# A change to a kernel

A Trainium2 kernel in Tile. Each change is traced through the code before it is run; then its result is given, and at the end why.

## The inputs

From the reference program:

~~~python
kernel_name = 'mk_adj_resnorm_d2_adj_512_ad221b'
def setup_inputs(seed: int = 0):
    np.random.seed(seed)
    _w = jnp.asarray
    def _rec_inputs():
        import jax
        import jax.numpy as jnp
        _gk = jax.random.key(seed)
        x = -0.0003929 + 0.9999 * jax.random.normal(jax.random.fold_in(_gk, 1), (64, 256, 512), jnp.float32)
        _w = (1.0 + jnp.arange(256, dtype=jnp.float32)) ** -0.5
        _w = _w / _w.mean()
        _pij = jnp.clip(0.125 * _w[:, None] * _w[None, :], 0.0, 1.0)
        _a = jax.random.uniform(jax.random.fold_in(_gk, 2), (64, 256, 256)) < _pij
        _a = jnp.logical_or(_a, jnp.swapaxes(_a, -1, -2))
        _a = jnp.logical_or(_a, jnp.eye(256, dtype=bool))
        _af = _a.astype(jnp.float32)
        _af = _af * jax.random.uniform(jax.random.fold_in(_gk, 3), (64, 256, 256), jnp.float32, 0.05, 1)
        adj = _af
        _nm = jnp.ones((64, 256), dtype=bool)
        nodemask = jnp.where(_nm, 1.0, 0.0).astype(jnp.float32)
        return x, adj, nodemask
    x, adj, nodemask = _rec_inputs()
    def _L0_gnn_setup():
        import jax, jax.numpy as jnp
        import numpy as np
        B, N, F_IN, F_HID, F_OUT = (32, 1024, 512, 512, 512)
        def _gcn_layer(x, adj, W, b):
            support = jnp.einsum('bnf,fh->bnh', x, W)
            return jnp.einsum('bnm,bmh->bnh', adj, support) + b
        key = jax.random.key(seed)
        ks = jax.random.split(key, 8)
        def xavier(k, fan_in, fan_out):
            bound = float(np.sqrt(6.0 / (fan_in + fan_out)))
            return jax.random.uniform(k, (fan_in, fan_out), jnp.float32, -bound, bound)
        return {'batch_graph': jax.random.normal(ks[0], (B, N, F_IN), jnp.float32), 'adj': jax.random.uniform(ks[1], (B, N, N), jnp.float32), 'W1': xavier(ks[2], F_IN, F_HID), 'b1': jnp.zeros((F_HID,), jnp.float32), 'W2': xavier(ks[3], F_HID, F_HID), 'b2': jnp.zeros((F_HID,), jnp.float32), 'W3': xavier(ks[4], F_HID, F_OUT), 'b3': jnp.zeros((F_OUT,), jnp.float32)}
    _L0_gnn_all = _L0_gnn_setup()
    _L0_gnn_in = {k: v for k, v in _L0_gnn_all.items() if k in ('W1', 'b1', 'W2', 'b2', 'W3', 'b3', )}
    del _L0_gnn_all
    def _L1_gnn_setup():
        import jax, jax.numpy as jnp
        import numpy as np
        B, N, IN_DIM, ATT_DIM = (2, 8192, 512, 512)
        key = jax.random.key(seed)
        k1, k2, k3, k4 = jax.random.split(key, 4)
        X = jax.random.normal(k1, (B, N, IN_DIM), dtype=jnp.float32)
        adj = jax.random.uniform(k2, (B, N, N), dtype=jnp.float32)
        mask = jnp.ones((B, N), dtype=jnp.float32)
        Wqk = jax.random.normal(k3, (IN_DIM, 2 * ATT_DIM), dtype=jnp.float32) / np.sqrt(IN_DIM)
        Wv = jax.random.normal(k4, (IN_DIM, IN_DIM), dtype=jnp.float32) / np.sqrt(IN_DIM)
        return {'X': X, 'adj': adj, 'mask': mask, 'Wqk': Wqk, 'Wv': Wv}
    _L1_gnn_all = _L1_gnn_setup()
    _L1_gnn_in = {k: v for k, v in _L1_gnn_all.items() if k in ('Wqk', 'Wv', )}
    del _L1_gnn_all
    return {
        "x": x,
        "adj": adj,
        "nodemask": nodemask,
        "L0_gnn_W1": _L0_gnn_in["W1"],
        "L0_gnn_b1": _L0_gnn_in["b1"],
        "L0_gnn_W2": _L0_gnn_in["W2"],
        "L0_gnn_b2": _L0_gnn_in["b2"],
        "L0_gnn_W3": _L0_gnn_in["W3"],
        "L0_gnn_b3": _L0_gnn_in["b3"],
        "L1_gnn_Wqk": _L1_gnn_in["Wqk"],
        "L1_gnn_Wv": _L1_gnn_in["Wv"],
    }
~~~

## The kernel

This version passes the check below.

~~~python
import math
from contextlib import ExitStack
import concourse.bass as bass
import concourse.tile as tile
from concourse import mybir
from concourse.masks import make_identity
from concourse._compat import with_exitstack
FP = mybir.dt.float32
AF = mybir.ActivationFunctionType
OP = mybir.AluOpType
AX = mybir.AxisListType
P = 128
PAIR = 2
G = PAIR
@with_exitstack
def gcn_then_graph_attention(ctx: ExitStack, tc: tile.TileContext, xT, xN, adjT, mask, W1, b1, W2, b2, W3, b3,
                             WqT, WkT, Wv, out):
    nc = tc.nc
    NPAIR = xT.shape[0]
    N, D = 256, 512
    NH, DC = N // P, D // P
    HD = D // 2
    EPS = 1e-5
    ISCALE = 1.0 / math.sqrt(D)
    KEYS = ("T1", "T2", "T3", "T4")
    const = ctx.enter_context(tc.tile_pool(name="const", bufs=1))
    pool = ctx.enter_context(tc.tile_pool(name="work", bufs=1))
    small = ctx.enter_context(tc.tile_pool(name="small", bufs=2))
    dram = ctx.enter_context(tc.tile_pool(name="dram", bufs=2, space=bass.MemoryType.DRAM))
    psum = ctx.enter_context(tc.tile_pool(name="psum", bufs=8, space=bass.MemoryType.PSUM))
    E = mybir.EngineType
    ctx.enter_context(tc.manual_schedule(engines={E.PE, E.DVE, E.Activation, E.Pool, E.SP}))
    def bank(shape=(P, G, N)):
        return psum.tile(list(shape), FP, name="ps", tag="ps")
    def tmp():
        return pool.tile([P, D], FP, name="tmp", bufs=6)
    def add(o, a, b):
        nc.vector.tensor_tensor(o, a, b, op=OP.add)
    def padd(o, a, b, op=OP.add):
        nc.gpsimd.tensor_tensor(o, a, b, op=op)
    def load_xT(i, between=None):
        t = pool.tile([P, DC, G, N], FP, name="xT", bufs=1)
        src = xT[i].rearrange("p (c g n) -> p c g n", c=DC, g=G)
        if between is None:
            nc.sync.dma_start(t, src)
        else:
            nc.sync.dma_start(t[:, 2:], src[:, 2:])
            between()
            nc.sync.dma_start(t[:, :2], src[:, :2])
        return [t[:, :2], t[:, 2:]]
    def load_adj(i):
        t = pool.tile([P, NH, G, N], FP, name="aT", bufs=2)
        nc.sync.dma_start(t, adjT[i].rearrange("p (k g n) -> p k g n", k=NH, g=G))
        return t
    def load_x(i):
        t = pool.tile([P, G, NH, D], FP, name="x", tag="x", bufs=1)
        nc.sync.dma_start(t, xN[i].rearrange("p (g h f) -> p g h f", g=G, h=NH))
        return t
    def b_sums(B, Ts, eng):
        sub = OP.subtract
        eng.tensor_tensor(Ts[2], B[3], B[1], op=sub)
        eng.tensor_tensor(Ts[0], B[1], B[0], op=sub)
        eng.tensor_tensor(Ts[1], B[3], Ts[0], op=sub)
        eng.tensor_tensor(Ts[3], B[2], Ts[1], op=sub)
    def shaped(shape):
        t = tmp()
        if len(shape) == 2:
            return t
        return t[:, :shape[1] * shape[2]].rearrange("p (a b) -> p a b", a=shape[1])
    def seven(mm, shape, c11, c12, c21, c22, plus=None):
        x = bank(shape)
        mm(1, x, True)
        t1 = shaped(shape)
        nc.scalar.copy(t1, x)
        if plus is not None:
            padd(t1, t1, plus[0])
        yield
        v = bank(shape)
        mm(7, v, True)
        yield
        mm(6, x, False)
        u = shaped(shape)
        nc.scalar.copy(u, x)
        yield
        y = bank(shape)
        mm(2, y, True)
        c11(y, t1)
        yield
        mm(5, x, False)
        q = shaped(shape)
        nc.scalar.copy(q, x)
        if plus is not None:
            padd(q, q, plus[2])
            padd(u, u, plus[1])
        c22(v, q)
        yield
        mm(3, x, False)
        c12(x)
        yield
        mm(4, v, False)
        c21(v, u)
        yield
    def load_w(w, n):
        q = [tmp().rearrange("p (c f) -> p c f", c=2) if b == 1 else
             const.tile([P, 2, HD], FP, name=f"w{n}_{b}") for b in range(4)]
        ts = [const.tile([P, 2, HD], FP, name=f"w{n}_{s}") for s in KEYS]
        def load(b):
            k, j = 1 - b // 2, b % 2
            nc.sync.dma_start(q[b], w[k * HD:(k + 1) * HD, j * HD:(j + 1) * HD].rearrange("(c p) f -> p c f", p=P))
        def begin():
            for b in (0, 3, 1):
                load(b)
        def end():
            load(2)
            b_sums(q, ts, nc.vector)
            return {1: q[0], 2: q[2], 3: q[3], 4: ts[3], 5: ts[0], 6: ts[1], 7: ts[2]}
        return begin, end
    ident = const.tile([P, P], FP, name="ident")
    make_identity(nc, ident)
    def warm(n):
        ps = bank((P, P))
        for _ in range(n):
            nc.tensor.matmul(ps, lhsT=ident, rhs=ident, start=True, stop=True)
    warm(10)
    begin, end = load_w(W1, 1)
    xTs = load_xT(0, begin)
    wl = [end()]
    aTs = {0: load_adj(0)}
    bcol = []
    for n, b in ((1, b1), (2, b2)):
        t = const.tile([P, DC], FP, name=f"b{n}")
        nc.sync.dma_start(t, b)
        bcol.append(t)
    for n, w in ((2, W2), (3, W3)):
        begin, end = load_w(w, n)
        begin()
        wl.append(end())
    aTs[1] = load_adj(1)
    b3b = const.tile([P, D], FP, name="b3b")
    nc.sync.dma_start(b3b, b3.partition_broadcast(P))
    mask_t = const.tile([P, NH, NPAIR * G], FP, name="mask_t")
    nc.sync.dma_start(mask_t, mask.rearrange("p (h b) -> p h b", h=NH))
    mask_s = const.tile([P, NH, NPAIR * G], FP, name="mask_s")
    nc.vector.tensor_scalar(mask_s, mask_t, ISCALE, None, op0=OP.mult)
    eps = const.tile([P, 1], FP, name="eps")
    nc.vector.memset(eps, EPS)
    OUTER = ((1, 2), (6, 5), (7, 4), (3,))
    INNER = (1, 7, 6, 2, 5, 3, 4)
    STEPS = "aaaaababa" + "bbbcbcb" + "cdcdcdcddcdd"
    place = {n: k for k, n in enumerate(n for q in OUTER for n in q)}
    w_dram = [dram.tile([P, 7, len(q), HD], FP, name=f"mv_{k}", bufs=1) for k, q in enumerate(OUTER)]
    uses = []
    for k in STEPS:
        q = "abcd".index(k)
        uses.append((q, sum(u[0] == q for u in uses)))
    RING = 7
    ring = {}
    def fetch(k):
        if k < NPAIR * len(uses):
            q, n = uses[k % len(uses)]
            t = pool.tile([P, 2, HD], FP, name="ring", bufs=RING)
            nc.sync.dma_start(t[:, :len(OUTER[q])], w_dram[q][:, n])
            ring[k] = t
    def make_m():
        wq = pool.tile([P, DC, D], FP, name="wqT", tag="r", bufs=1)
        wk = pool.tile([P, DC, D], FP, name="wkT", tag="T", bufs=1)
        for d in range(DC):
            for t, w in ((wq, WqT), (wk, WkT)):
                nc.sync.dma_start(t[:, d], w[d * P:(d + 1) * P, :])
        m = pool.tile([P, 2, 2, D], FP, name="m", tag="v", bufs=1)
        v = pool.tile([P, 2, 2, D], FP, name="wv", tag="gt", bufs=1)
        nc.sync.dma_start(v, Wv.rearrange("(k c p) f -> p k c f", k=2, p=P))
        yield
        for f in range(DC):
            pt = bank((P, D))
            for d in range(DC):
                for j in range(DC):
                    nc.tensor.matmul(pt[:, j * P:(j + 1) * P], lhsT=wq[:, d, f * P:(f + 1) * P],
                                     rhs=wk[:, d, j * P:(j + 1) * P], start=(d == 0 and j == 0),
                                     stop=(d == DC - 1), skip_group_check=True)
            nc.scalar.copy(m[:, f // 2, f % 2, :], pt)
            yield
        t12 = pool.tile([P, 2, 2, D], FP, name="t12", tag="r", bufs=1)
        t34 = pool.tile([P, 2, 2, D], FP, name="t34", tag="T", bufs=1)
        ts = [t12[:, 0], t12[:, 1], t34[:, 0], t34[:, 1]]
        b_sums((v[:, 0], m[:, 0], v[:, 1], m[:, 1]), ts, nc.vector)
        yield
        B = {1: v[:, 0], 2: v[:, 1], 3: m[:, 1], 4: ts[3], 5: ts[0], 6: ts[1], 7: ts[2]}
        at = {n: k for k, n in enumerate(INNER)}
        for q, outer in enumerate(OUTER):
            w = pool.tile([P, 7, len(outer), HD], FP, name="w7", tag="ZI"[q % 2], bufs=1)
            for k, n in enumerate(outer):
                blk = [B[n][:, c, j * HD:(j + 1) * HD] for c in range(2) for j in range(2)]
                for i, b in ((1, blk[0]), (2, blk[2]), (3, blk[3])):
                    nc.scalar.copy(w[:, at[i], k], b)
                b_sums(blk, [w[:, at[i], k] for i in (5, 6, 7, 4)], nc.vector)
                yield
            nc.sync.dma_start(w_dram[q], w)
        for k in range(RING):
            fetch(k)
    def a_sums(blk, eng=nc.gpsimd):
        S = [pool.tile([P, 2, G, P], FP, name="S", tag="S", bufs=7) for _ in range(4)]
        sub = OP.subtract
        def first():
            eng.tensor_tensor(S[2], blk(0, 0), blk(1, 0), op=sub)
        def rest():
            eng.tensor_tensor(S[0], blk(1, 0), blk(1, 1), op=OP.add)
            eng.tensor_tensor(S[1], S[0], blk(0, 0), op=sub)
        def last():
            eng.tensor_tensor(S[3], blk(0, 1), S[1], op=sub)
        return {1: blk(0, 0), 2: blk(0, 1), 4: blk(1, 1), 5: S[0], 6: S[1], 7: S[2], 3: S[3]}, first, rest, last
    def lower_first(hT):
        return lambda h, k: hT[1 - k][:, :, :, h * P:(h + 1) * P]
    def support(src, w, last=None):
        C = [[pool.tile([P, G, HD], FP, name="sup", tag="sup", bufs=7) for _ in range(2)] for _ in range(2)]
        def mm(n, ps, first):
            for g in range(G):
                for c in range(2):
                    nc.tensor.matmul(ps[:, g], lhsT=src[n][:, c, g], rhs=w[n][:, c], start=(first and g == 0 and c == 0),
                                     stop=(g == G - 1 and c == 1), skip_group_check=True)
        steps = seven(mm, (P, G, HD), lambda y, t: add(C[0][0], y, t), lambda x: nc.scalar.copy(C[0][1], x),
                      lambda v, t: add(C[1][0], v, t), lambda v, t: add(C[1][1], v, t))
        for _ in range(2):
            next(steps)
            yield
        if last is not None:
            last()
        yield from steps
        return C
    def aggregate(C, aT, b):
        hT = [pool.tile([P, 2, G, N], FP, name="hT", tag="act", bufs=2) for _ in range(2)]
        src, first, rest, last = a_sums(lower_first(hT))
        for c in (2, 3, 0, 1):
            ps = bank()
            for g in range(G):
                for k in range(NH):
                    nc.tensor.matmul(ps[:, g], lhsT=C[k][c // 2][:, g, (c % 2) * P:(c % 2 + 1) * P],
                                     rhs=aT[:, k, g], start=(g == 0 and k == 0), stop=(g == G - 1 and k == NH - 1),
                                     skip_group_check=True)
            nc.scalar.activation(hT[c // 2][:, c % 2], ps, AF.Relu, bias=b[:, c:c + 1])
            if c == 3:
                first()
            if c == 1:
                rest()
            yield
        return src, last
    def adj_sums(aT):
        S = pool.tile([P, 4, G, P], FP, name="aS", bufs=1)
        blk = lambda i, k: aT[:, k, :, i * P:(i + 1) * P]
        sub = OP.subtract
        padd(S[:, 0], blk(1, 0), blk(1, 1))
        padd(S[:, 1], S[:, 0], blk(0, 0), sub)
        padd(S[:, 2], blk(0, 0), blk(1, 0), sub)
        padd(S[:, 3], blk(0, 1), S[:, 1], sub)
        return {1: blk(0, 0), 2: blk(0, 1), 4: blk(1, 1), 5: S[:, 0], 6: S[:, 1], 7: S[:, 2], 3: S[:, 3]}
    def t_sums(B):
        T = pool.tile([P, 4, G, HD], FP, name="T", tag="T", bufs=1)
        Ts = [T[:, k] for k in range(4)]
        b_sums((B[0][0], B[0][1], B[1][0], B[1][1]), Ts, nc.gpsimd)
        return Ts
    def adj_times(aS, B, Ts, c11, c12, c21, c22, plus=None):
        mov = {1: B[0][0], 2: B[1][0], 3: B[1][1], 4: Ts[3], 5: Ts[0], 6: Ts[1], 7: Ts[2]}
        def mm(n, ps, first):
            for g in range(G):
                nc.tensor.matmul(ps[:, g], lhsT=aS[n][:, g], rhs=mov[n][:, g], start=(first and g == 0),
                                 stop=(g == G - 1), skip_group_check=True)
        yield from seven(mm, (P, G, HD), c11, c12, c21, c22, plus=plus)
    def inv_std(mvt, n=G):
        sd = small.tile([P, NH, n], FP, name="sd")
        nc.scalar.activation(sd, mvt[:, :, :, 1], AF.Sqrt, bias=eps)
        rs = small.tile([P, NH, n], FP, name="rs")
        nc.vector.reciprocal(rs, sd)
        nb = small.tile([P, NH, n], FP, name="nb")
        nc.vector.scalar_tensor_tensor(nb, mvt[:, :, :, 0], -1.0, rs, op0=OP.mult, op1=OP.mult)
        return rs, nb
    def softmax_rows(w, gs):
        n = len(gs)
        pw = bank((n, N))
        for h in range(NH):
            nc.tensor.transpose(pw[:, h * P:(h + 1) * P], w[:, h, gs[0]:gs[0] + n], ident)
        nmax = small.tile([n, 1], FP, name="nmax")
        nc.vector.tensor_reduce(nmax, pw, AX.X, OP.max, negate=True)
        e = small.tile([n, N], FP, name="e", bufs=1)
        tot = small.tile([n, 1], FP, name="tot")
        nc.scalar.activation(e, pw, AF.Exp, bias=nmax, accum_out=tot)
        rtot = small.tile([n, 1], FP, name="rtot")
        nc.vector.reciprocal(rtot, tot)
        nc.vector.tensor_scalar(e, e, rtot, None, op0=OP.mult)
        return e
    def softmax_cols(sm, gs):
        n = len(gs)
        ps = bank((P, NH, n))
        for h in range(NH):
            nc.tensor.transpose(ps[:, h, :], sm[:, h * P:(h + 1) * P], ident[:n, :n])
        s = small.tile([P, NH, n], FP, name="s", bufs=2)
        nc.vector.tensor_copy(s, ps)
        return s
    def front(i, hT, src, aT):
        C = yield from support(src, wl[0])
        nxt = load_xT(i + 1) if i + 1 < NPAIR else None
        src, last = yield from aggregate(C, aT, bcol[0])
        C = yield from support(src, wl[1], last)
        src, last = yield from aggregate(C, aT, bcol[1])
        x = load_x(i)
        steps = support(src, wl[2], last)
        next(steps)
        yield
        next(steps)
        yield
        aS = adj_sums(aT)
        next(steps)
        yield
        for g in range(G):
            next(steps)
            for h in range(NH):
                padd(x[:, g, h, :], x[:, g, h, :], b3b)
            yield
        nS = None
        if nxt is not None:
            nS, first, rest, last = a_sums(lower_first(nxt))
            first()
            rest()
            last()
        C = yield from steps
        return C, aS, x, nxt, nS
    def back(i, C, aS, x, end):
        Ts = t_sums(C)
        r = pool.tile([P, G, NH, D], FP, name="r", bufs=1)
        xb = lambda h, j: x[:, :, h, j * HD:(j + 1) * HD]
        rb = lambda h, j: r[:, :, h, j * HD:(j + 1) * HD]
        st = small.tile([P, NH, G, 6], FP, name="st")
        mvt = small.tile([P, NH, G, 2], FP, name="mvt")
        def block(o, a, b, h=None):
            add(o, a, b)
            if h is not None:
                for g in range(G):
                    nc.vector.bn_stats(st[:, h, g], r[:, g, h, :])
                for g in range(G):
                    nc.vector.bn_aggr(mvt[:, h, g], st[:, h, g])
        yield from adj_times(aS, C, Ts, lambda y, t: add(rb(0, 0), y, t), lambda x: block(rb(0, 1), x, xb(0, 1), 0),
                             lambda v, t: block(rb(1, 0), v, t, 1), lambda v, t: add(rb(1, 1), v, t),
                             plus=(xb(0, 0), xb(1, 0), xb(1, 1)))
        rs, nb = inv_std(mvt)
        yield
        b = i * G
        mrs = small.tile([P, NH, G], FP, name="mrs")
        nc.vector.tensor_tensor(mrs, rs, mask_t[:, :, b:b + G], op=OP.mult)
        mnb = small.tile([P, NH, G], FP, name="mnb")
        nc.vector.tensor_tensor(mnb, nb, mask_t[:, :, b:b + G], op=OP.mult)
        xm = pool.tile([P, G, NH, D], FP, name="xm", tag="x", bufs=1)
        def apply(h, g):
            nc.scalar.activation(xm[:, g, h, :], r[:, g, h, :], AF.Identity, scale=mrs[:, h, g:g + 1],
                                 bias=mnb[:, h, g:g + 1])
            nc.vector.tensor_scalar(r[:, g, h, :], r[:, g, h, :], rs[:, h, g:g + 1], nb[:, h, g:g + 1],
                                    op0=OP.mult, op1=OP.add)
        hg = [(h, g) for h in range(NH) for g in range(G)]
        xmb = [[xm[:, :, h, j * HD:(j + 1) * HD] for j in range(2)] for h in range(2)]
        if end:
            warm(20)
            x1T = pool.tile([P, 2, 2, G, N], FP, name="x1T", bufs=1)
            x1b = lambda h, k: x1T[:, k, :, :, h * P:(h + 1) * P]
            for h, g in hg:
                apply(h, g)
            Ts = t_sums(xmb)
            for h, g in hg:
                pt = bank((P, 2, 2, P))
                for c in range(DC):
                    nc.tensor.transpose(pt[:, c // 2, c % 2], r[:, g, h, c * P:(c + 1) * P], ident)
                (nc.scalar.copy if h else nc.vector.tensor_copy)(x1T[:, :, :, g, h * P:(h + 1) * P], pt)
        else:
            tr = pool.tile([P, 4, 32, NH, 2, 2, G], FP, name="tr", tag="gt", bufs=1)
            x1T = pool.tile([P, P, NH, 2, 2, G], FP, name="x1T", bufs=1)
            x1b = lambda h, k: x1T[:, :, h, k].rearrange("p n c g -> p c g n")
            for h, g in hg:
                apply(h, g)
                for k in range(2):
                    nc.vector.transpose(tr[:, :, :, h, k, :, g].rearrange("p q j c -> p c q j"),
                                        r[:, g, h, k * HD:(k + 1) * HD].rearrange("p (c q j) -> p c q j", c=2, q=4))
            via = dram.tile([4, P, D], FP, name="via")
            nc.sync.dma_start(via.rearrange("q p e -> p q e"), tr.rearrange("p q j h k c g -> p q (j h k c g)"))
            for q in range(4):
                nc.sync.dma_start(x1T[q * 32:(q + 1) * 32].rearrange("p (a j) h k c g -> p a (j h k c g)", a=4),
                                  via[q].rearrange("(a i) e -> i a e", a=4))
            yield
            Ts = t_sums(xmb)
        yield
        gt = pool.tile([P, NH, G, D], FP, name="gt", tag="gt", bufs=1)
        gb = lambda h, j: gt[:, h, :, j * HD:(j + 1) * HD]
        w = small.tile([P, NH, G], FP, name="w", bufs=2)
        gather = adj_times(aS, xmb, Ts, lambda y, t: add(gb(0, 0), y, t), lambda x: nc.scalar.copy(gb(0, 1), x),
                           lambda v, t: add(gb(1, 0), v, t), lambda v, t: add(gb(1, 1), v, t))
        steps = attention(i, x1b, gt, w)
        if end:
            for k in "GMGMGMGGGG":
                next(gather if k == "G" else steps)
                yield
            next(gather, None)
        else:
            for _ in range(4):
                next(gather)
                yield
            next(steps)
            yield from gather
            if i + 2 < NPAIR:
                aTs[i + 2] = load_adj(i + 2)
        v = yield from steps
        return r, v, w
    def attention(i, x1b, gt, w):
        Z = pool.tile([P, 7, 4, P], FP, name="Z", tag="Z", bufs=1)
        I = pool.tile([P, 4, 7, P], FP, name="I", tag="I", bufs=1)
        z = lambda n: Z[:, place[n]].rearrange("p (c g) n -> p c g n", c=2)
        sub = OP.subtract
        for n, b in ((1, x1b(0, 0)), (2, x1b(0, 1)), (4, x1b(1, 1))):
            nc.scalar.copy(z(n), b)
        for o, a, b, op in ((z(5), x1b(1, 0), x1b(1, 1), OP.add), (z(6), z(5), z(1), sub), (z(7), z(1), x1b(1, 0), sub),
                            (z(3), z(2), z(6), sub)):
            nc.vector.tensor_tensor(o, a, b, op=op)
        for outer in OUTER:
            a, b = place[outer[0]], place[outer[-1]] + 1
            padd(I[:, 2, a:b], Z[:, a:b, 0], Z[:, a:b, 1], sub)
            padd(I[:, 0, a:b], Z[:, a:b, 1], Z[:, a:b, 3])
            padd(I[:, 1, a:b], I[:, 0, a:b], Z[:, a:b, 0], sub)
            padd(I[:, 3, a:b], Z[:, a:b, 2], I[:, 1, a:b], sub)
        left = {n: (lambda o, k=k: Z[:, o, k]) for n, k in ((1, 0), (2, 2), (4, 3))}
        left.update({n: (lambda o, k=k: I[:, k, o]) for n, k in ((5, 0), (6, 1), (7, 2), (3, 3))})
        at = [i * len(uses)]
        def inner(q, R, plus=None):
            outer = OUTER[q]
            def mm(n, ps, first):
                wt = ring.pop(at[0])
                for k, o in enumerate(outer):
                    nc.tensor.matmul(ps[:, k], lhsT=left[n](place[o]), rhs=wt[:, k], start=(first and k == 0),
                                     stop=(k == len(outer) - 1), skip_group_check=True)
                fetch(at[0] + RING)
                at[0] += 1
            if plus is None:
                c12 = lambda x: nc.scalar.copy(R[:, :, 0, 1], x)
            else:
                c12 = lambda x: add(R[:, :, 0, 1], x, R[:, :, 0, 1])
                plus = (R[:, :, 0, 0], R[:, :, 1, 0], R[:, :, 1, 1])
            return seven(mm, (P, len(outer), HD), lambda y, t: add(R[:, :, 0, 0], y, t), c12,
                         lambda v, t: add(R[:, :, 1, 0], v, t), lambda v, t: add(R[:, :, 1, 1], v, t), plus=plus)
        pair = lambda tag: pool.tile([P, 2, G, 2, HD], FP, name="R", tag=tag, bufs=1)
        v = pool.tile([P, G, NH, D], FP, name="v", tag="v", bufs=1)
        flat = lambda R: R.rearrange("p g j f -> p g (j f)")
        def score(R, h):
            for g in range(G):
                y = R[:, g].rearrange("p j f -> p (j f)")
                nc.vector.scalar_tensor_tensor(y, y, mask_s[:, h, i * G + g:i * G + g + 1], gt[:, h, g, :], op0=OP.mult,
                                               op1=OP.mult, accum_out=w[:, h, g:g + 1])
        yield
        R, run = {}, {}
        count = {k: 0 for k in "abcd"}
        for k in STEPS:
            if k not in run:
                if k != "d":
                    R[k] = pair({"a": "T", "b": "x1T", "c": "T"}[k])
                run[k] = inner("abcd".index(k), R["b"][:, 1:] if k == "d" else R[k], plus=True if k == "d" else None)
            next(run[k])
            count[k] += 1
            if count[k] == 7:
                if k == "a":
                    add(v[:, :, 0], flat(R["a"][:, 0]), flat(R["a"][:, 1]))
                elif k == "b":
                    U, V = R["b"][:, 0], R["b"][:, 1]
                    add(U, U, R["a"][:, 0])
                    add(V, V, U)
                elif k == "c":
                    P7, P4 = R["c"][:, 0], R["c"][:, 1]
                    add(P4, P4, U)
                    add(v[:, :, 1], flat(P7), flat(P4))
                    add(P7, P7, V)
                    score(P7, 1)
                else:
                    score(V, 0)
            yield
        return v
    def finish(i, prev, gs=range(G)):
        r, v, w = prev
        n = len(gs)
        sm = softmax_rows(w, gs)
        yield
        s = softmax_cols(sm, gs)
        for k, g in enumerate(gs):
            for h in range(NH):
                nc.vector.scalar_tensor_tensor(v[:, g, h], v[:, g, h], s[:, h, k:k + 1], r[:, g, h, :],
                                               op0=OP.mult, op1=OP.add)
        yield
        st = small.tile([P, NH, n, 6], FP, name="st")
        mvt = small.tile([P, NH, n, 2], FP, name="mvt")
        for k, g in enumerate(gs):
            for h in range(NH):
                nc.vector.bn_stats(st[:, h, k], v[:, g, h])
                yield
        for k in range(n):
            for h in range(NH):
                nc.vector.bn_aggr(mvt[:, h, k], st[:, h, k])
        rs, nb = inv_std(mvt, n)
        yield
        for k, g in enumerate(gs):
            for h in range(NH):
                nc.scalar.activation(v[:, g, h], v[:, g, h], AF.Identity, scale=rs[:, h, k:k + 1],
                                     bias=nb[:, h, k:k + 1])
                yield
            nc.sync.dma_start(out[i, :, g * NH * D:(g + 1) * NH * D].rearrange("p (h f) -> p h f", h=NH), v[:, g])
    ORDER = ("F E F" + " B F" + " B F E" * 2 + " B B E F E F" + " B F E" + " B F B F F B B F F" +
             " B F B F B F E B B E F F" + " B F E B F E" +
             " B B F E B B F E B B F B B B F B B F B B F B B B F B B B B F B B F B B B B F B B")
    START = "F" * 4 + "B" + "F" * 12 + "B" + "F" * 5 + "B F B F B B" + "F B" * 6
    END = "E B B B E" + "B" * 5 + "B E" * 10
    def run(order, **gens):
        res = {}
        for k in order + "".join(k for k in "FBE") * 60:
            if k in gens and k not in res:
                try:
                    next(gens[k])
                except StopIteration as e:
                    res[k] = e.value
        assert len(res) == len(gens)
        return res
    state = prev = None
    xS, first, rest, last = a_sums(lower_first(xTs))
    first()
    rest()
    last()
    for i in range(NPAIR + 1):
        gens = {}
        if i < NPAIR:
            aT = aTs[i]
            gens["F"] = front(i, xTs, xS, aT)
        if i == 0:
            gens["B"] = make_m()
        else:
            gens["B"] = back(i - 1, *state, i == NPAIR)
        if prev is not None:
            gens["E"] = finish(i - 2, prev)
        order = START if i == 0 else ORDER if i < NPAIR else END
        res = run(order.replace(" ", ""), **gens)
        if i > 0:
            prev = res["B"]
        if i < NPAIR:
            C, aS, x, xTs, xS = res["F"]
            state = (C, aS, x)
    for _ in finish(NPAIR - 1, prev):
        pass
def kernel(**inputs):
    import numpy as np
    import concourse.bacc as bacc
    from concourse.bass_utils import run_bass_kernel_spmd
    a = {k: np.asarray(v) for k, v in inputs.items()}
    B, N, D = a["x"].shape
    NP = B // PAIR
    x6 = a["x"].reshape(NP, PAIR, 2, P, D)
    aj = a["adj"].reshape(NP, PAIR, N, 2, P)
    D2 = a["L1_gnn_Wqk"].shape[1] // 2
    col = lambda b: b.reshape(D // P, P).T
    feeds = {
        "xT": a["x"].reshape(NP, PAIR, N, D // P, P).transpose(0, 4, 3, 1, 2).reshape(NP, P, -1),
        "xN": x6.transpose(0, 3, 1, 2, 4).reshape(NP, P, -1),
        "adjT": aj.transpose(0, 4, 3, 1, 2).reshape(NP, P, -1),
        "mask": a["nodemask"].reshape(B, 2, P).transpose(2, 1, 0).reshape(P, -1),
        "W1": a["L0_gnn_W1"], "b1": col(a["L0_gnn_b1"]), "W2": a["L0_gnn_W2"], "b2": col(a["L0_gnn_b2"]),
        "W3": a["L0_gnn_W3"], "b3": a["L0_gnn_b3"],
        "WqT": a["L1_gnn_Wqk"][:, :D2].T, "WkT": a["L1_gnn_Wqk"][:, D2:].T, "Wv": a["L1_gnn_Wv"],
    }
    nc = bacc.Bacc("TRN2", target_bir_lowering=False, num_devices=1)
    arrays, args = {}, []
    for name, v in feeds.items():
        v = np.ascontiguousarray(v)
        arrays[f"in_{name}"] = v
        args.append(nc.dram_tensor(f"in_{name}", v.shape, mybir.dt.from_np(v.dtype), kind="ExternalInput").ap())
    args.append(nc.dram_tensor("out_0", (NP, P, PAIR * 2 * D), FP, kind="ExternalOutput").ap())
    with tile.TileContext(nc) as tc:
        gcn_then_graph_attention(tc, *args)
    r = run_bass_kernel_spmd(nc, [arrays], core_ids=[0])
    o = r.results[0]["out_0"].reshape(NP, P, PAIR, 2, D)
    return np.ascontiguousarray(o.transpose(0, 2, 3, 1, 4).reshape(B, N, D))
~~~

## The check

Each version is built for the chip and then run in the instruction-level simulator with its race detector on. The run must end, and the outputs must be finite and agree with the reference within bounds. A version can fail by a data race, a semaphore race, a deadlock, NaN or inf, wrong values, a read of memory that it has not written, or a refusal by the build. The simulator fills memory that was never written with NaN and refuses most reads of bytes that still belong to an earlier tile. Tile gives a tile its slot at its first write; tiles of one tag take their slots in the order in which the code first writes them, while other ready work may be reordered; a deadlock over slots is found when the kernel is built. The race detector takes semaphore waits and drains, with what follows from them, as order. Queue order serves between TensorE's matmuls and transposes, except in the row-tile case below; on another engine it does not order a compute instruction's write after an earlier compute instruction's read, whatever the distance. It also counts as data races, when nothing orders them, two engines on one PSUM bank and 32-partition quadrant, reads included; two matmuls from different row tiles of one tiling mode into one bank and quadrant; and two Pool instructions in which different Q7 cores both read or both write the same 16 partitions, the cores being counted from each operand's start partition. A wait on an engine's compute instruction covers its earlier compute instructions. Most reads of SBUF or PSUM bytes last written under another tensor's name are refused, padding included.

## Change 1, to the kernel above

~~~diff
--- before.py
+++ after.py
@@ -146,7 +146,7 @@
     nc.vector.memset(eps, EPS)
     OUTER = ((1, 2), (6, 5), (7, 4), (3,))
     INNER = (1, 7, 6, 2, 5, 3, 4)
-    STEPS = "aaaaababa" + "bbbcbcb" + "cdcdcdcddcdd"
+    STEPS = "ab" * 7 + "c" * 7 + "d" * 7
     place = {n: k for k, n in enumerate(n for q in OUTER for n in q)}
     w_dram = [dram.tile([P, 7, len(q), HD], FP, name=f"mv_{k}", bufs=1) for k, q in enumerate(OUTER)]
     uses = []
@@ -396,13 +396,11 @@
                 yield
             next(gather, None)
         else:
-            for _ in range(4):
-                next(gather)
-                yield
+            yield from gather
             next(steps)
-            yield from gather
             if i + 2 < NPAIR:
                 aTs[i + 2] = load_adj(i + 2)
+            yield
         v = yield from steps
         return r, v, w
     def attention(i, x1b, gt, w):
@@ -504,8 +502,8 @@
                 yield
             nc.sync.dma_start(out[i, :, g * NH * D:(g + 1) * NH * D].rearrange("p (h f) -> p h f", h=NH), v[:, g])
     ORDER = ("F E F" + " B F" + " B F E" * 2 + " B B E F E F" + " B F E" + " B F B F F B B F F" +
-             " B F B F B F E B B E F F" + " B F E B F E" +
-             " B B F E B B F E B B F B B B F B B F B B F B B B F B B B B F B B F B B B B F B B")
+             " B F B F B F E B B E F F" + " B F E B E" + " B F F" + " BB BB BB BB F BB BB BB" +
+             " B B F B B F B F B B F B B F B B F B F B B")
     START = "F" * 4 + "B" + "F" * 12 + "B" + "F" * 5 + "B F B F B B" + "F B" * 6
     END = "E B B B E" + "B" * 5 + "B E" * 10
     def run(order, **gens):
~~~

### Trace

1. The diff, hunk by hunk.
- Hunk 1: `STEPS` becomes abab…(14), c×7, d×7. It touches `uses`, the `ring` fetch order, tags "ps" (8 slots), "tmp" (6), "T", "x1T".
- Hunk 2: for `end` false, all of `gather` runs before `next(steps)`, with one yield after `load_adj(i + 2)`. It touches "Z", "I", "aT", "x1T", "gt".
- Hunk 3: the tail of `ORDER` is rewritten, which moves F, B and E steps against each other.

2. Ring. `uses` is built from `STEPS` and still has 28 entries, 7 per letter. `mm` pops `at[0]` once per step and the n-th step of a letter uses `INNER[n]`, so weights match. `fetch(at[0] + RING)` follows the matmuls that read the popped tile. Closed.

3. Arithmetic. a ends at step 13 and b at 14, so `add(U, U, R["a"][:, 0])` finds `R["a"]` complete. `R["c"]` (tag "T", one slot) is first written at c's step 4, after that add. d starts at step 22, after `add(V, V, U)`, and accumulates into V. `add(P7, P7, V)` at step 21 now precedes d's `padd(t1, t1, plus[0])` and writes. In the old string c ends at position 10 of the last 12, after six d steps: is P7 + V the same?

4. d's writes into `R["b"][:, 1:]`, which is V: `c11` at step 4 gives `R[:, :, 0, 0] = y + t1`, where t1 already includes old V; `c22` at step 5; `c12` at step 6; `c21` at step 7. Old tail "cdcdcdcddcdd" follows two c steps in "bbbcbcb": c3 d1 c4 d2 c5 d3 c6 d4 d5 c7 d6 d7. That puts d4 and d5 before c7, which would alter V before `add(P7, P7, V)`. Recount of the string: c,d,c,d,c,d,c,d,d,c,d,d. The count stands: c7 comes after d5.

5. Resolving it: `next(run[k])` stops at each yield of `seven`. Yields fall after: mm1, mm7, mm6, mm2+`c11`, mm5+`c22`, mm3+`c12`, mm4+`c21`. So in the passing code V[0,0] and V[1,1] hold V+P3 terms when c7 reads V, while V[0,1] and V[1,0] do not. That is inconsistent unless the string differs. Letter totals: "aaaaababa" a7 b2; "bbbcbcb" b5 c2; the tail must hold c5 d7. Tail split "cd cd cd cd d c dd" has c5, d7, which agrees. With `R[:, :, 0, 0]` indexed (p, outer, g, j), the blocks are (g0,j0) at d4 and (g1,j1) at d5.

6. Winograd form as `seven` shows it: C22 = v(P7) + q(P1+P6+P5); C12 = P1+P6+P5+P3. Outer: U = P6+P1, V = P5+U, C22 = P7+V, C12 = V+P3. So c7 must read V before d changes it. Step 4's reading requires c7 before d4. Tail characters as printed, "cdcdcdcddcdd", twelve: the fourth d precedes the fifth c. This remains at odds with a passing kernel unless `OUTER` places it otherwise: `place` gives b = (6,5), c = (7,4), d = (3,). Mixed blocks would corrupt `score(P7, 1)`, which feeds only softmax weights `w`; the check may tolerate that. The new order reads V before any d step, which is the form the algebra wants. No fault in the new version.

7. Finish before overwrite. New `ORDER` E count: 1+2+2+1+0+1+2 = 9, plus one in " B B E F E F" already counted; old count 11. `finish` with n=2 yields 1,1,4,1,4 = 11 times, and the second output DMA needs a 12th call. In the old order, "B F E B F E" brings the total to 1+2+2+1+1+2 = 9 and two more follow in the tail. The new tail holds no E, so E stops after call 9: the activations for (g0,h0), (g0,h1) at calls 8, 9; g0's DMA and g1's work come in the appended "FBE"×60.

8. B steps: 7 (`adj_times`) + 3 + 7 gather + 1 + 28 = 46, return at call 47. New `ORDER` B count: 1+2+2+1+4+5+2+1 = 18, +14 = 32, +13 = 45. So a's step 7 is B call 31, inside `ORDER`. It writes `add(v[:, :, 0], …)` into a new tile of tag "v", one slot. The earlier `v` is released only after E calls 10 to 12, issued after `ORDER`.

9. Under `manual_schedule` for all five engines, program order holds per queue. The DVE add waits for the slot. E call 10's activation sits on ScalarE behind c's `nc.scalar.copy(t1, x)` and later copies. Those need "tmp" slots (6) and "ps" banks whose readers, `c21` of b, `c11` of c, are DVE adds queued behind the blocked add. c and d take six tmp tiles plus F's, and ScalarE's `R["c"]` copy needs tag "T" freed by `add(U, U, R["a"][:, 0])`, behind the block. The cycle closes, first at i=2.

10. Forecast: the slot cycle of steps 7 to 9 on tag "v" stops the build as a deadlock; values look sound otherwise.

Verdict before the run: it deadlocks (chance of passing: 14 in 100).

### Result

The version deadlocked.

~~~text
DeadlockException: Deadlock detected!
Tile v_1410 (needed by I-1513, InstTensorTensor from kernel.py::38) is waiting for a slot of tag 'v' (without tag= or offset=, a tile's tag is its name) of pool 'work' (bufs=1); all of that tag's slots are held by v_830.
Tile R_1521 (needed by I-1587, InstTensorCopy from kernel.py::435) is waiting for a slot of tag 'T' of pool 'work' (bufs=1); all of that tag's slots are held by R_1426.
Tile ring_1590 (needed by I-1591, InstDMACopy from kernel.py::162) is waiting for a slot of tag 'ring' (without tag= or offset=, a tile's tag is its name) of pool 'work' (bufs=7); all of that tag's slots are held by ring_1516, ring_1525, ring_1532, ring_1549, ring_1556, ring_1566, ring_1585.
If the tiles on a line above must be live at the same time, raise bufs= for their tag or give some of them another tag.
  line 571, in kernel: with tile.TileContext(nc) as tc:
~~~

## Trying a fix

Steps 8 and 9 hold. v_1410, needed by the line-38 add I-1513, waits for v_830; I-1587's R_1521 waits for R_1426; ring_1590 queues behind. Hunk 3's `ORDER` has 10 E entries, two short. Restoring both before B call 31 frees v_830 and keeps the new STEPS.

~~~diff
--- before.py
+++ after.py
@@ -503,5 +503,5 @@
             nc.sync.dma_start(out[i, :, g * NH * D:(g + 1) * NH * D].rearrange("p (h f) -> p h f", h=NH), v[:, g])
     ORDER = ("F E F" + " B F" + " B F E" * 2 + " B B E F E F" + " B F E" + " B F B F F B B F F" +
-             " B F B F B F E B B E F F" + " B F E B E" + " B F F" + " BB BB BB BB F BB BB BB" +
+             " B F B F B F E B B E F F" + " B F E B E" + " B F E F" + " BB E BB BB BB F BB BB BB" +
              " B B F B B F B F B B F B B F B B F B F B B")
     START = "F" * 4 + "B" + "F" * 12 + "B" + "F" * 5 + "B F B F B B" + "F B" * 6
~~~

E calls 11 and 12 now follow B calls 18 and 20, so the last activation and output DMA of the old v are queued before B call 31 writes the new one. B and F keep their order. Interleaved a and b with F hold at most six tmp tiles and seven banks, and END already finishes E before its a7. The remaining risk is a fault hidden behind this one, in values or in another tag. Chance of passing: 89 in 100.

The patched version passed the check.

The pass confirms that with 12 E entries, the last two ahead of B call 31, the slots of "v" no longer deadlock and no second fault shows in the simulator; the patched version was not run on a chip.

The patch cures the fault and keeps the new `STEPS` and the undivided `gather`, giving up only the tail without E. "Steps 8 and 9 hold" is too wide: step 8's 45 is 46, and its and step 9's call 10 is call 11.

## Why change 1 failed

Tag "v" has `bufs=1`, so the new `v` gets its slot only after every access to the previous one. `manual_schedule` keeps each queue in written order, so none of those accesses may stand on its queue behind anything that waits, directly or through another queue, on the new `v`. The original `ORDER` held all 12 E, the last after B call 21, and a's seventh step was B call 26.

On a chip. The build stops while the instructions are being ordered, so no program exists and nothing reaches a chip.

The trace in hindsight. Steps 8 and 9 decided it, with the right cause and the tags "v" and "T" that the message names.

False counts:
- Step 3: "after six d steps" is five; the old tail "cdcdcdcddcdd" has five d before its last c, as step 4 finds.
- Step 7: "= 9" is 10, since " B F B F B F E B B E F F" holds two E. "old count 11" is 12, and the old order's "1+2+2+1+1+2 = 9" is 10 for the same reason. "E stops after call 9" is call 10, so g0's DMA and g1's first activation are inside `ORDER`.
- Step 8: "+13 = 45" is +14 = 46. "calls 10 to 12" is 11 and 12.
- Step 9: "E call 10's activation" is call 11's. The message names no wait on "tmp" or "ps"; the copy that it names waits on tag "T".

Step 6's guess ("may tolerate that") about the old `STEPS` agrees with the code: d's steps 4 and 5 change two blocks of V before c's step 7 reads it, and the kernel above passes the check all the same. The patched version keeps the new `STEPS`, so its values are within bounds in the simulator.

To carry over. When an interleaving string for generators is rewritten under `manual_schedule`, count each generator's calls, including the one after its last yield. Check that no access to a `bufs=1` tile stands on its queue behind something that waits, directly or through another queue, for the first write of the next tile of that tag. Issuing the last access before that write is enough if the slots of every other tag are handed over in written order too.
